# A change to a kernel

A Trainium2 kernel in Tile. Each change is traced through the code before it is run; then its result is given, and at the end why.

## The inputs

From the reference program:

~~~python
kernel_name = 'mk_adj_ffn_d1_adj_256_b60fc5'
~~~

The reference program's inputs, by name, type and shape:

~~~text
x: float32 [4096, 256]
adj: float32 [4096, 4096]
L0_gnn_neigh_W: float32 [256, 256]
L0_gnn_lin_W: float32 [256, 512]
L0_ffn_ln1_w: float32 [256]
L0_ffn_ln2_w: float32 [256]
L0_ffn_wq: float32 [256, 256]
L0_ffn_wk: float32 [128, 256]
L0_ffn_wv: float32 [128, 256]
L0_ffn_wo: float32 [256, 256]
L0_ffn_router_w: float32 [8, 256]
L0_ffn_w1: float32 [8, 682, 256]
L0_ffn_w2: float32 [8, 256, 682]
L0_ffn_w3: float32 [8, 682, 256]
~~~

## The kernel

This version passes the check below. Parts that the changes do not touch are left out, as marked.

~~~python
from contextlib import ExitStack
from itertools import cycle
import concourse.bass as bass
import concourse.tile as tile
from concourse import mybir
from concourse.masks import make_identity, make_causal_mask
from concourse._compat import with_exitstack
F32 = mybir.dt.float32
I32 = mybir.dt.int32
SP = mybir.EngineType.SP
AF = mybir.ActivationFunctionType
ALU = mybir.AluOpType
AX = mybir.AxisListType
PSUM = bass.MemoryType.PSUM
P = 128
N = 4096
C = 256
NB = 8
TB = 4
NH, NKV, HD = 4, 2, 64
HEAD_ORDER = (0, 2, 1, 3)
NE = 8
HID = 682
NF = 5
TAIL = HID - NF * P
T0 = 64
ORDER = (3, 0, 4, 1, 5, 2, 6, 7)
W13 = 2 * NF * P + P
Q = HD // 2
EPS_LN = 1e-5
EPS_RMS = 1e-6
LIMIT = 60.0
GR = 256
SM = 128
NA = -((NE * (GR - 1) - 2 * (N - 512)) // GR)
NW = -((NE * (GR - 1) - 2 * N) // GR)
NG = NW + (2 * N - NW * GR + NE * (SM - 1)) // SM
ALONE = 9
LAST = 3
RARE = 4
NM = NG - RARE
TURNS = list(range(ALONE)) + [
    g for _, g in sorted(
        ((g - first + 0.5) / (end - first), g)
        for first, end in ((ALONE, NW - LAST), (NW, NM)) for g in range(first, end)
    )
# ... lines 47 to 52 stand in the diff
    tc: tile.TileContext,
    x: bass.AP,
    adj: bass.AP,
    neigh_w: bass.AP,
    lin_t: bass.AP,
    wqkv: bass.AP,
    wo_t: bass.AP,
    router_t: bass.AP,
    ln1: bass.AP,
    ln2: bass.AP,
    w13: bass.AP,
    w2: bass.AP,
    cos: bass.AP,
    sin: bass.AP,
    out: bass.AP,
    left_over: bass.AP,
    rare_table: bass.AP,
    rare_mine: bass.AP,
):
    nc = tc.nc
    ctx.enter_context(tc.manual_schedule())
    const = ctx.enter_context(tc.tile_pool(name="const", bufs=1))
    ident = const.tile([P, P], F32, name="ident")
    make_identity(nc, ident)
    tri = const.tile([P, P], F32, name="tri")
    nc.gpsimd.memset(tri, 1.0)
    nc.gpsimd.affine_select(
        out=tri, in_=tri, pattern=[[1, P]], compare_op=ALU.is_gt, fill=0.0,
        base=0, channel_multiplier=-1,
    )
    ones = const.tile([P, P], F32, name="ones")
    nc.gpsimd.memset(ones, 1.0)
    run = [const.tile([P, NE], F32, name=f"run{b}") for b in range(NB + 1)]
    for e in range(NE):
        nc.gpsimd.memset(run[0][:, e : e + 1], float(e * REG))
# ... lines 88 to 99 left out
    cos_l = const.tile([P, TB, HD // 2], F32, name="cos_l")
    sin_l = const.tile([P, TB, HD // 2], F32, name="sin_l")
# ... lines 102 to 109 left out
    qT = [
# ... lines 111 to 125 left out
    def power(dst, src, scale, eps):
        nc.gpsimd.tensor_scalar(dst, src, scale, eps, op0=ALU.mult, op1=ALU.add)
        nc.gpsimd.tensor_tensor(dst, dst, half[:, 0 : dst.shape[1]], op=ALU.pow)
    BOTH = (1.0 + EPS_RMS, EPS_LN * EPS_RMS)
    def normed(dst, b, t, scale):
        nc.vector.tensor_scalar(
            dst, res[b][:, t, :], mv[b][:, t, 0:1], scale, op0=ALU.subtract, op1=ALU.mult
        )
    kv_scope = ExitStack()
    kvp = kv_scope.enter_context(tc.tile_pool(name="kv", bufs=1))
    kT = [kvp.tile([P, 512], F32, name=f"kT{b}") for b in range(NB)]
    vv = [kvp.tile([P, TB, NKV * HD], F32, name=f"vv{b}") for b in range(NB)]
    neighbours = [
        kT[NB - 1].rearrange("p (r i) -> p r i", r=2),
        vv[NB - 1].rearrange("p (r t) c -> p r (t c)", r=2),
# ... lines 141 to 147 left out
        for t, ps in enumerate(banks):
            for c in range(2):
                nc.tensor.matmul(
                    ps[:, 0 : C + 1], neighbours[c][:, r, t * P : (t + 1) * P], m_sb[:, c, :],
                    start=(c == 0), stop=(c == 1),
                )
        deg = pool.tile([P, 2], F32, tag="deg", name=f"deg_{b}_{r}")
        for t, ps in enumerate(banks):
            nc.vector.tensor_scalar_add(deg[:, t : t + 1], ps[:, C : C + 1], 1.0)
        nc.vector.reciprocal(deg, deg)
        for t, ps in enumerate(banks):
            x1 = res[b][:, 2 * r + t, :]
            nc.vector.scalar_tensor_tensor(
                x1, ps[:, 0:C], deg[:, t : t + 1], x1, op0=ALU.mult, op1=ALU.add
            )
    def ratio(pool, b):
        r = pool.tile([P, TB, 1], F32, tag="ratio", name=f"ratio_{b}", bufs=1)
        nc.vector.reciprocal(r, both[b])
        nc.vector.tensor_mul(r, r, rstd[b])
        return r
    def rotated(pool, b, t, hT, pj, ro, r2, cs, sn, unscale):
        for c in range(2):
            nc.tensor.matmul(
                pj[:, 0 : QK + NE], hT[:, c, t * P : (t + 1) * P], wqkv_sb[:, c, 0 : QK + NE],
                start=(c == 0), stop=(c == 1),
            )
        nc.scalar.activation(
            first_lg[b][:, t, :], pj[:, QK : QK + NE], AF.Copy, scale=unscale[:, t]
        )
        qk = pj[:, 0:QK].rearrange("p (h s d) -> p h s d", s=2, d=HD // 2)
        nc.vector.tensor_mul(
            ro.rearrange("p h s d -> p (h s) d"), qk.rearrange("p h s d -> p (h s) d"),
            cs.to_broadcast([P, 12, HD // 2]),
        )
        for s in range(2):
            nc.vector.tensor_mul(
                r2[:, :, s, :], qk[:, :, 1 - s, :], sn.to_broadcast([P, 6, HD // 2])
# ... lines 185 to 190 stand in the diff
        for c in range(2):
            nc.tensor.matmul(
                trf[:, 3, :], hT[:, c, t * P : (t + 1) * P], wqkv_sb[:, c, QK + NE :],
                start=(c == 0), stop=(c == 1),
            )
        for m in range(3):
# ... lines 197 to 203 stand in the diff
        tc.tile_pool(name="gs", bufs=1) as gs,
        tc.tile_pool(name="gx", bufs=2) as gx,
        tc.tile_pool(name="g_tr", bufs=2, space=PSUM) as p_tr,
        tc.tile_pool(name="g_pj", bufs=2, space=PSUM) as p_pj,
        tc.tile_pool(name="g_acc0", bufs=2, space=PSUM) as p_acc0,
        tc.tile_pool(name="g_acc1", bufs=2, space=PSUM) as p_acc1,
    ):
        blocks = {}
        def load_x(b):
            nc.sync.dma_start(res[b], x_blocks[b])
        def load(n):
            if n < NB * NB:
                blocks[n] = adjs.tile([P, TB, 512], F32, tag="a", name=f"a_{n // NB}_{n % NB}")
                nc.sync.dma_start(blocks[n], adj[n // NB, n % NB])
        for h in range(2):
            some = slice(h * TB // 2, (h + 1) * TB // 2)
            nc.sync.dma_start(res[0][:, some], x_blocks[0][:, some])
        wn_sb, l2_sb = qT[4][:, :, 0:C], qT[5][:, :, 0:C]
        nc.scalar.dma_start(wn_sb, neigh_w.rearrange("(c p) o -> p c o", p=P))
        nc.scalar.dma_start(l2_sb, lin_t[C : 2 * C, :].rearrange("(c p) o -> p c o", p=P))
        m_sb = gw.tile([P, 2, C + 1], F32, name="m_sb")
        l1_sb = qT[6][:, :, 0:C]
        nc.scalar.dma_start(l1_sb, lin_t[0:C, :].rearrange("(c p) o -> p c o", p=P))
        wn_less = kT[0].rearrange("p (c o) -> p c o", c=2)
        for n in range(2):
            load_x(1 + n)
            load(n)
        for b in range(3, 6):
            load_x(b)
        tables = {}
        def load_tables(b):
            if b < NB - 1:
                tables[b] = gx.tile([P, 2, 512], F32, tag="tables", name=f"tables_{b}", bufs=1)
            for k, (table, last_sb) in enumerate(((cos, cos_l), (sin, sin_l))):
# ... lines 238 to 252 left out
        def load_rest():
# ... lines 254 to 259 left out
            for j in range(2):
                nc.sync.dma_start(wo_sb[j * HD : (j + 1) * HD, :, 0:C], wo_h[j])
# ... lines 262 to 264 left out
        def scale_rest():
            for c in range(2):
                for at, end, ln in (
                    (0, QK, ln1_sb), (QK, QK + NE, ln2_sb), (QK + NE, 512 + NE, ln1_sb)
                ):
                    w = wqkv_sb[:, c, at:end]
                    nc.scalar.activation(w, w, AF.Copy, scale=ln[:, c : c + 1])
        def bounds():
            ps = p_pj.tile([P, 512], F32, tag="pj", name="p_bounds")
            gram = ps[:, 0 : 3 * HD].rearrange("p (m i) -> p m i", m=3)
            for m in range(3):
                for c in range(2):
                    for j in range(2):
                        head = wqkv_sb[:, c, m * P + j * HD : m * P + (j + 1) * HD]
                        nc.tensor.matmul(
                            gram[j * HD : (j + 1) * HD, m, :], head, head,
                            start=(c == 0), stop=(c == 1), skip_group_check=True,
                        )
            squares = gx.tile([P, HD], F32, tag="rot", name="squares", bufs=1)
# ... lines 284 to 287 left out
        def turn_wo():
            transposed_wo = qT[5][:, :, 0:C]
# ... lines 290 to 295 left out
            nc.scalar.copy(transposed_wo, tr.rearrange("p c j i -> p c (j i)"))
        def router_wo():
            transposed_wo = qT[5][:, :, 0:C]
            ps = p_pj.tile([P, 512], F32, tag="pj", name="p_wo")
# ... lines 300 to 305 left out
            nc.scalar.copy(
                wo_sb[:, :, C:], ps[:, 0 : 2 * NE].rearrange("p (j e) -> p j e", j=2)
            )
        def negate_weights():
            for k in range(2):
                nc.scalar.activation(
                    wn_less[:, k, :], wn_sb[:, k, :], AF.Identity,
                    bias=wn_sb[:, k, C - 1 : C], scale=-1.0,
# ... lines 314 to 316 left out
        def fold(c):
            pm = p_pj.tile([P, 512], F32, tag="pj", name=f"pm_{c}")
# ... lines 319 to 323 left out
            nc.scalar.activation(m_sb[:, c, 0:C], pm[:, :C], AF.Copy, scale=-1.0)
# ... lines 325 to 334 left out
        def transposed(src, dst):
            for h in range(2):
# ... lines 337 to 340 left out
                cols = slice(h * 2 * P, (h + 1) * 2 * P)
                nc.scalar.copy(dst[:, :, cols], tr.rearrange("p c t i -> p c (t i)"))
        turned = {}
        def scales_x(b, at_a_time=TB):
            for t in range(0, TB, at_a_time):
                some = slice(t, t + at_a_time)
                stats(gx, b, range(TB)[some])
                power(rstd[b][:, some], mv[b][:, some, 1:2], 1.0, EPS_LN)
# ... lines 349 to 354 left out
        def turned_x(b):
            turned[b] = qT[b % 4]
            transposed(lambda t, c: g[b][:, t // 2 * 2 + c, t % 2, :], turned[b])
        def halve_x(b):
            nc.scalar.copy(
# ... lines 360 to 368 left out
        sums_at = [
            (
                *(qT[NB - 1][:, c].rearrange("p (k i) -> p k i", k=2) for c in range(2)),
# ... lines 372 to 390 left out
        def features(b):
# ... lines 392 to 394 left out
            for h in range(2):
                pj = p_pj.tile([P, 2, C], F32, tag="pj", name=f"pf_{b}_{h}")
                for t in range(2):
                    for c in range(2):
                        at = (2 * h + t) * P
                        nc.tensor.matmul(
                            pj[:, t, :], fT[:, c, at : at + P], l1_sb[:, c, :],
# ... lines 402 to 404 left out
                nc.vector.tensor_add(x1, x1, pj)
        def aggregate(b, steps):
# ... lines 407 to 413 left out
            for jb in range(NB):
# ... lines 415 to 421 left out
                ):
# ... lines 423 to 430 left out
                    if i == 3:
                        if jb == NB - 1:
                            nc.scalar.copy(u2, p[1])
# ... lines 434 to 447 left out
        def turn_banks(b, r):
            return (
                p_pj.tile([P, 512], F32, tag="pj", name=f"ph_{b}_{r}"),
# ... lines 451 to 456 left out
        def qkv(b):
            made = {}
# ... lines 459 to 463 left out
            def norm():
                made["h0"] = [
                    t.rearrange("p (t c) -> p t c", t=2)
                    for t in (kT[b], vv[b].rearrange("p t c -> p (t c)"))
                ]
                for t in range(TB):
                    nc.vector.tensor_scalar(
                        in_order(made["h0"][t // 2][:, t % 2, :]), in_groups(res[b][:, t, :]),
                        mv[b][:, t, 0:1], both[b][:, t], op0=ALU.subtract, op1=ALU.mult,
                    )
                made["ratio"] = ratio(gx, b)
            def leave():
                for n, h0 in enumerate(made.pop("h0")):
                    nc.sync.dma_start(
                        turning[b % 2][n * 2 * P : (n + 1) * 2 * P].rearrange(
                            "(t p) c -> p t c", p=P
                        ),
                        h0,
                    )
            def fetch():
                made["z"] = qT_all[:, (b + 1) * 1024 : (b + 2) * 1024] if b + 2 < NB else last_z
                squares = turning[b % 2].rearrange("(m i) (g e) -> g i m e", i=Q, g=4)
                for n in range(4):
                    nc.sync.dma_start(
                        made["z"][n * Q : (n + 1) * Q].rearrange("p (m e) -> p m e", e=2 * Q),
                        squares[n],
                    )
            def turn():
                made["hT"] = qT[b]
                z = made.pop("z").rearrange("p (m c d) -> p c m d", c=2, d=Q)
                for c in range(2):
                    nc.vector.transpose(
                        qT[b][:, c, :].rearrange("p (m i) -> p m i", i=Q), z[:, c]
                    )
            def values_and_logits():
                for h in range(2):
                    pj = p_tr.tile([P, 2, 2, P], F32, tag="tr", name=f"pv_{b}_{h}")
                    pj = pj.rearrange("p c t i -> p c (t i)")
                    for i in range(2):
                        at = (2 * h + i) * P
                        for c in range(2):
                            nc.tensor.matmul(
# ... lines 506 to 512 stand in the diff
                            first_lg[b][:, t, :], pj[:, i, 0:NE], AF.Copy,
                            scale=made["ratio"][:, t],
                        )
            def turned_heads(ms):
                pjs = [p_pj.tile([P, 512], F32, tag="pj", name=f"pq_{b}_{m}") for m in ms]
                for m, pj in zip(ms, pjs):
                    for c in range(2):
                        nc.tensor.matmul(
                            pj, wqkv_sb[:, c, m * P : (m + 1) * P], made["hT"][:, c, :],
                            start=(c == 0), stop=(c == 1),
                        )
                for m, pj in zip(ms, pjs):
                    to = kT[b] if m == 2 else qT[b][:, m, :]
                    rot = gx.tile([P, 512], F32, tag="rot", name=f"rot_{b}_{m}", bufs=1)
                    nc.vector.tensor_mul(to, pj, tables[b][:, 0, :])
                    for n in range(4):
                        nc.scalar.activation(
                            rot[n * Q : (n + 1) * Q, :], pj[(n ^ 1) * Q : ((n ^ 1) + 1) * Q, :],
                            AF.Copy, scale=1.0 if n % 2 else -1.0,
                        )
                    nc.gpsimd.tensor_mul(rot, rot, tables[b][:, 1, :])
                    nc.gpsimd.tensor_add(to, to, rot)
            return [
                [scales, lambda: turn_tables(b)], [norm, leave], [],
                [values_and_logits, lambda: turned_heads((2,))], [lambda: turned_heads((0, 1))],
            ], {
                (2, "end"): [fetch], (2, "loaded"): [lambda: spread_tables(b)],
                (3, "end"): [turn],
            }
        scales_x(0, TB // 2)
        for t in range(TB):
            normed_x(0, t)
        idle = p_pj.tile([P, TB, P], F32, tag="pj", name="idle")
        negate_weights()
# ... lines 547 to 587 left out
        nc.scalar.copy(m_late, m_sb)
        load_tables(NB - 1)
    with (
        tc.tile_pool(name="sp", bufs=1) as sp,
        tc.tile_pool(name="eg", bufs=1) as eg,
        tc.tile_pool(name="ex", bufs=2) as ex,
        tc.tile_pool(name="ax", bufs=2) as ax,
        tc.tile_pool(name="a_y", bufs=1, space=PSUM) as p_y,
        tc.tile_pool(name="a_ms", bufs=1, space=PSUM) as p_ms,
    ):
        sc_scope, ctx_h = ExitStack(), ExitStack()
        p_sc0, p_sc1, p_sc2 = (
            sc_scope.enter_context(tc.tile_pool(name=f"a_sc{n}", bufs=bufs, space=PSUM))
# ... lines 601 to 611 left out
        def lend(b, region, after_slots):
            at = b * 1024
            room = {"res": res_all, "qT": qT_all, "late": late}[region][:, at : at + 1024]
            lent.append((slot_now[0] + after_slots, (region, b), room))
        def room_for_probs():
            for known in [k for k in lent if k[0] <= slot_now[0]]:
                lent.remove(known)
                if known[1] not in given_back:
                    ring.insert(0, known[2])
                    homes[id(known[2])] = known[1]
            room = ring.pop(0)
            ring.append(room)
            assert room_of.get(id(room)) not in probs
            return room
        homes, room_of = {}, {}
        lend(3, "late", 0)
        def give_back(keys):
            given_back.update(keys)
            ring[:] = [r for r in ring if homes.get(id(r)) not in given_back]
        p_sc = cycle((p_sc0, p_sc2, p_sc1))
        p_sa = cycle((p_sc0, p_sc2))
        y_banks = [
            pool.tile([P, 512], F32, tag=tag, name=name) for pool, tag, name in (
                (p_sc1, "sc", "y_first"), (p_sc1, "sc", "y_second"), (p_y, "y", "y_third"),
            )
        ]
        y_next = [0]
        def next_bank():
            y_next[0] += 1
            return y_banks[(y_next[0] - 1) % 3]
        def two_banks(name):
            return (
                p_ms.tile([P, 512], F32, tag="ms", name=name), y_banks[y_next[0] % 3],
            )
        latest = []
        def order_of(b):
            whole, (d0, *part) = range(TB * b), range(TB * b, TB * b + TB)
            if not b:
                return [d0, *part]
# ... lines 651 to 657 stand in the diff
        sum_rooms = [
            room.rearrange("p (j i) -> p j i", j=2)
            for room in (
                *(late[:, k * 1024 : (k + 1) * 1024] for k in (5, 4)),
                *(sum_all[:, k * 1024 : (k + 1) * 1024] for k in (0, 1)),
# ... lines 663 to 690 stand in the diff
            off = max(s - TB * b, 0) * P
            pt = probs[b, p, s]
            first, second = order_of(b)[0:2]
            if s == first:
                sums[b, p] = sum_rooms[(2 * ORDER.index(b) + p) % 4]
                if b == 0:
                    nc.vector.tensor_copy(sums[b, p], pt)
                return
            before = probs[b, p, first] if s == second and b else sums[b, p]
            nc.vector.tensor_add(
                sums[b, p][:, :, off:], before[:, :, off:], pt[:, :, : 512 - off]
            )
        def values(b, p, s):
            sb, i = divmod(s, TB)
            off = i * P if sb == b else 0
# ... lines 706 to 719 stand in the diff
            nc.scalar.copy(ys[b, p], first)
            nc.vector.tensor_add(ys[b, p], ys[b, p], second)
        def normalize_pair(b, p):
            den = p_ms.tile([P, 512], F32, tag="ms", name=f"dn_{b}_{p}")
            total = sums.pop((b, p))
            for j in range(2):
                nc.tensor.matmul(
                    den[j * HD : (j + 1) * HD, :], ones[:, 0:HD], total[:, j, :],
                    start=True, stop=True,
                )
            rden = ax.tile([P, 512], F32, tag="rden", name=f"rden_{b}_{p}")
            nc.scalar.copy(rden, den)
            nc.vector.reciprocal(rden, rden)
            nc.vector.tensor_mul(ys[b, p], ys[b, p], rden)
        def denominators(b):
            den = p_ms.tile([P, 512], F32, tag="ms", name=f"dn_{b}")
            for p in range(2):
                total = sums.pop((b, p))
                for j in range(2):
                    h = 2 * p + j
                    nc.tensor.matmul(
                        den[32 * h : 32 * (h + 1), :], ones[:, 0:32], total[:, j, :],
                        start=True, stop=True, skip_group_check=True, tile_position=(0, 32 * h),
                    )
            dens = ax.tile([P, 512], F32, tag="rden", name=f"dens_{b}")
            nc.scalar.copy(dens, den)
            narrow = ax.tile([P, 16], F32, tag="narrow", name=f"narrow_{b}")
            for h in range(NH):
                nc.sync.dma_start(
                    narrow[32 * h : 32 * (h + 1), :],
                    dens[32 * h : 32 * h + 1, :].rearrange("o (k i) -> o k i", i=16),
                )
            narrows[b] = narrow
        def inverted(b):
            narrow = narrows.pop(b)
            nc.vector.reciprocal(narrow, narrow)
            at = ORDER.index(b) % 2
# ... lines 757 to 759 left out
            for p in range(2):
                for j in range(2):
                    h = 2 * p + j
                    nc.sync.dma_start(
                        qT[b][j * HD : (j + 1) * HD, p, :],
                        inverses[at, h : h + 1, :].to_broadcast([HD, 512]),
                    )
        def normalize(b):
            for p in range(2):
                nc.vector.tensor_mul(ys[b, p], ys[b, p], qT[b][:, p, :])
# ... lines 770 to 794 left out
        def residual(b):
# ... lines 796 to 801 left out
            if b == ORDER[-1]:
                free(put, "first sums", "the tokens of the first groups are others")
                join(put, "last x")
        def squared(b, h):
            if h == 0:
                squares[b] = ax.tile([P, TB, 1], F32, tag="ss", name=f"ss_{b}")
            for t in range(2 * h, 2 * h + 2):
                nc.scalar.activation(
                    qT[b][:, 0, 0:C], flats[b][:, t, 0:C], AF.Square, accum_out=squares[b][:, t]
                )
            if h == 1:
                power(squares[b], squares[b], 1.0 / C, EPS_RMS)
                lend(b, "qT", 4)
# ... lines 815 to 825 left out
        def choose(b):
            pr = picks[b][1]
            nc.scalar.activation(pr, pr, AF.Exp)
# ... lines 829 to 858 left out
        def place(b):
            row = flats[b]
            oh1, oh2, m1, m2, den, took = chosen.pop(b)
            k = ORDER.index(b)
# ... lines 863 to 870 left out
            else:
                pls = two_banks(f"pl_{b}")
                for r in range(2):
                    some = slice(r * HP, (r + 1) * HP)
                    for i, w in ((0, tri), (1, ones)):
                        for h in range(2):
                            to = slice(h * HP, (h + 1) * HP)
                            nc.tensor.matmul(
                                pls[r][to, i * n : (i + 1) * n], w[some, to], flat[0][some],
# ... lines 880 to 904 left out
        def scaled(b, t):
# ... lines 906 to 908 left out
            nc.gpsimd.iota(
                row[:, t, C : C + 1].bitcast(I32), pattern=[[0, 1]],
                base=b * 512 + t * P, channel_multiplier=1,
# ... lines 912 to 917 left out
        def scatter(b, t, k):
# ... lines 919 to 929 left out
            if b == ORDER[-1]:
                free(put, "first reads", "the rows of the first groups are others")
# ... lines 932 to 983 left out
        def last_qkv():
            b, made = NB - 1, {}
            turning_l = tc.dram_tile([512, C], F32, name="turning_l")
            z = late[:, LATE_Z : LATE_Z + 1024]
            def norm():
# ... lines 989 to 994 left out
                made["ratio"] = ratio(ax, b)
# ... lines 996 to 1004 left out
            def turn():
                made["hT"] = qT[b]
                parts = z.rearrange("p (m c d) -> p c m d", c=2, d=Q)
                for c in range(2):
                    nc.vector.transpose(
                        qT[b][:, c, :].rearrange("p (m i) -> p m i", i=Q), parts[:, c]
                    )
            def rotate(t, pj):
                room = hTs[t % 2]
                ro, r2 = (
                    room.rearrange("p k i -> p (k i)")[:, k : k + 384].rearrange(
                        "p (h s d) -> p h s d", s=2, d=HD // 2
# ... lines 1017 to 1019 left out
                rotated(
                    ax, b, t, made["hT"], pj, ro, r2,
                    cos_l[:, t, None, :], sin_l[:, t, None, :], made["ratio"],
                )
                made[t] = ro
            def turn_heads(t, bank):
                tr = bank.rearrange("p (c t i) -> p c t i", c=2, t=2)
                heads(ax, b, t, made["hT"], made.pop(t), tr)
# ... lines 1028 to 1050 left out
        def guard():
            six = {}
            def first():
# ... lines 1054 to 1079 left out
            return [first], [None], [second]
        pad = eg.tile([P, ROW], F32, name="pad")
        nc.gpsimd.memset(pad, 0.0)
        nc.gpsimd.iota(
            pad[:, C : C + 1].bitcast(I32), pattern=[[0, 1]], base=N, channel_multiplier=1
        )
        nc.sync.dma_start(lists[NE * REG :, :], pad)
        def step_iota(name, n, first, step):
            t = eg.tile([P, n], F32, name=name)
            nc.gpsimd.iota(
                t, pattern=[[step, n]], base=first, channel_multiplier=0,
# ... lines 1091 to 1096 left out
        base = eg.tile([P, NE + 1], F32, name="base")
        nc.gpsimd.iota(
            base, pattern=[[REG, NE + 1]], base=0, channel_multiplier=0,
# ... lines 1100 to 1104 left out
        def make_table(b, whole, g0, n):
# ... lines 1106 to 1109 left out
            nc.vector.tensor_sub(left, run[b], base[:, 0:NE])
# ... lines 1111 to 1130 left out
            nc.vector.tensor_sub(skip, base[:, 1 : NE + 1], base[:, 0:NE])
# ... lines 1132 to 1136 left out
            skips = eg.tile([P, n, NE], F32, tag="skips", name="skips" + k)
            nc.vector.tensor_mul(skips, past, skip[:, None, :].to_broadcast([P, n, NE]))
            first = eg.tile([P, n, 1], F32, tag="first", name="first" + k)
            nc.vector.tensor_reduce(first, skips, AX.X, ALU.add)
            ff = first.rearrange("p g o -> p (g o)")
            nc.vector.scalar_tensor_tensor(
                ff, ff, base[:, 0:1], starts[size][:, 0:n], op0=ALU.add, op1=ALU.add
# ... lines 1144 to 1155 left out
            if whole:
# ... lines 1157 to 1159 left out
                nc.vector.scalar_tensor_tensor(
                    base[:, 0:NE], left, float(size), base[:, 0:NE], op0=ALU.mult, op1=ALU.add
# ... lines 1162 to 1176 left out
        def write_pads():
            for e in range(NE):
# ... lines 1179 to 1181 left out
                free(put, "first reads", "the rows of the first groups come before the list's end")
# ... lines 1183 to 1213 left out
        def loaded(i, get):
            if i < NA:
                free(get, "late writes", "the rows of the first groups are whole by then")
                join(get, "first reads")
# ... lines 1218 to 1258 left out
        def begin_inputs():
# ... lines 1260 to 1264 left out
            for h in range(n):
                nc.scalar.copy(in_groups(tokens[:, h]), in_order(listed[:, h]))
# ... lines 1267 to 1273 left out
            for c in range(2):
                nc.scalar.activation(
                    xT[:, c, :], tr[:, c].rearrange("p h i -> p (h i)"), AF.Copy,
                    scale=ln2_sb[:, c : c + 1],
# ... lines 1278 to 1287 left out
        def scale_inputs(k):
            xT = room_for_inputs(k)
            for c in range(2):
                nc.scalar.activation(
                    xT[:, c, :].rearrange("p (m i) -> p m i", i=Q), turned_of[k][:, c],
                    AF.Copy, scale=ln2_sb[:, c : c + 1],
# ... lines 1294 to 1318 left out
        def sums13(k):
# ... lines 1320 to 1326 left out
            for n, name in enumerate(("S1", "S2", "S4")):
                m[name] = rooms13[SPLIT13.index(k) % 2][:, n]
# ... lines 1329 to 1334 left out
        def sums_x(k, turned):
            xT = inputs_of[TURNS[k]]
            room = kT[6 + SPLIT13.index(k) % 2].rearrange("p (n i) -> p n i", n=4)
# ... lines 1338 to 1352 left out
        def hidden_seven(k, step, behind, pending=None):
# ... lines 1354 to 1356 left out
            room_x = (
                qT_all[:, 2 * (2 * W13) + W2 :] if SPLIT13.index(k) % 2
# ... lines 1359 to 1366 left out
            for n, (k0, k1) in enumerate(((0, NF - 1), (NF - 1, NF))):
                q = Part()
                q.chunks = range(k0, k1)
                q.rows = slice(k0, k1)
# ... lines 1371 to 1385 left out
            def product(q, bank, left, right, first=False):
                for n, c in enumerate(q.chunks):
                    nc.tensor.matmul(
                        bank[:, n, :], m[left][:, c, :], m[right],
                        start=first and n == 0, stop=True, skip_group_check=True,
                    )
            def copied(dst, q, bank):
                nc.scalar.copy(dst, bank[:, 0 : len(q.chunks), :])
# ... lines 1394 to 1462 left out
        def split(k, hT):
# ... lines 1464 to 1468 left out
            for n, s in enumerate(("S1", "S2", "S4")):
                m[s] = kT[SEVEN.index(k) % 2 * 3 + n][:, 0 : 3 * P].rearrange("p (j i) -> p j i", j=3)
# ... lines 1471 to 1477 left out
        def sums2(k):
# ... lines 1479 to 1485 left out
            for n, s in enumerate(("T1", "T2", "T4")):
                m[s] = vv[SEVEN.index(k) % 2 * 3 + n][:, 0:3, :]
# ... lines 1488 to 1493 left out
        def seven_products(k):
# ... lines 1495 to 1513 left out
            c = [vv[6 + k % 2].rearrange("p (r h) o -> p r h o", r=2)[:, r] for r in range(2)]
            u2 = u4 = c[0][:, 1]
            u3 = c[1][:, 1]
            nc.scalar.copy(u2, p[1])
# ... lines 1518 to 1525 left out
        def hidden(k, step=None, behind=None):
# ... lines 1527 to 1530 left out
            early = behind in turned_of
            if early:
                scale_inputs(behind)
            for q in range(0, NF + 1, 2):
# ... lines 1535 to 1561 left out
                if q == 0 and behind is not None:
                    for j in turns_in.pop(k, []):
                        turn(j)
                    if not early:
# ... lines 1566 to 1577 left out
        def combine(k):
# ... lines 1579 to 1598 left out
            def products(h):
                cols = slice(h * P, (h + 1) * P)
                for q in range(NF + 1):
                    nc.tensor.matmul(
                        ps[h if last else 0][:, h, :],
                        hT[:, q, cols], w2_sb[:, q, :], start=(q == 0), stop=(q == NF),
# ... lines 1605 to 1611 left out
            for h in range(n):
                if last:
                    products(h)
                if seven or n == 1:
                    nc.scalar.activation(
                        y[:, h, :],
                        done[h].rearrange("p h o -> p (h o)") if seven else ps[0][:, h, :],
                        AF.Copy, scale=gt[:, h],
# ... lines 1620 to 1635 left out
                if i < NA:
                    free(put, "last x", "the tokens of the first groups are others")
                    join(put, "first sums")
# ... lines 1639 to 1653 left out
        keys = [(b, p, s) for b in ORDER for p in range(2) for s in order_of(b)]
        PLACES = len(keys) // 2
        later = {}
        taken = {n // 2 for n, (b, p, s) in enumerate(keys) if s == order_of(b)[-1]}
# ... lines 1658 to 1675 left out
        for n, (b, p, s) in enumerate(keys[:-1]):
            if s == order_of(b)[-1]:
# ... lines 1678 to 1688 left out
        later.setdefault(end - 12, []).append(
            lambda: give_back([("qT", b) for b in range(NB)]
# ... lines 1691 to 1699 left out
        for n, (b, p, s) in enumerate(keys):
            for m in range(scored, min(n + LEAD + (s == order_of(b)[0]) + 1, len(keys))):
# ... lines 1702 to 1712 left out
            if s == order_of(b)[-1]:
# ... lines 1714 to 1789 left out
):
    nc = tc.nc
    const = ctx.enter_context(tc.tile_pool(name="y_const", bufs=1))
    sb = ctx.enter_context(tc.tile_pool(name="y_sb", bufs=2))
# ... lines 1794 to 1797 left out
    columns = const.tile([P, P], F32, name="y_columns")
    tiles = const.tile([P, N // P], F32, name="y_tiles")
    for t, n in ((columns, 1), (tiles, P)):
        nc.gpsimd.iota(
            t, pattern=[[n, t.shape[-1]]], base=0, channel_multiplier=0,
# ... lines 1803 to 1812 left out
    for i in range(RARE):
        at = entry(table[0:1, 0, i : i + 1], NE * REG)
        r = sb.tile([P, ROW], F32, tag="r", name=f"y_rows_{i}")
        nc.sync.dma_start(r, lists[bass.ds(at, P), :])
        e = entry(table[0:1, 1, i : i + 1], NE - 1)
        w13_sb = sb.tile([P, 2, W13], F32, tag="w13", name=f"y_w13_{i}")
        nc.sync.dma_start(w13_sb, w13[bass.ds(e, 1)].rearrange("o p c w -> p (o c) w"))
        w2_sb = sb.tile([P, NF + 1, C], F32, tag="w2", name=f"y_w2_{i}")
        nc.sync.dma_start(w2_sb, w2[bass.ds(e, 1)].rearrange("o p k c -> p (o k) c"))
        x2 = sb.tile([P, 2, 4, Q], F32, tag="x2", name=f"y_x2_{i}")
        nc.vector.tensor_copy(x2, r[:, 0:C].rearrange("p (g c d) -> p c g d", g=4, c=2))
        tr = p_y.tile([P, 2, P], F32, tag="y", name=f"y_tr_{i}")
        xT = sb.tile([P, 2, P], F32, tag="xT", name=f"y_xT_{i}")
        for c in range(2):
            nc.tensor.transpose(tr[:, c, :], x2[:, c].rearrange("p g d -> p (g d)"), ident)
            nc.scalar.activation(
                xT[:, c, :], tr[:, c, :], AF.Copy, scale=ln2_sb[:, c : c + 1]
            )
        hT = sb.tile([P, NF + 1, P], F32, tag="hT", name=f"y_hT_{i}")
# ... lines 1832 to 1839 left out
        for q in range(NF):
            h1, h3 = product(2 * q), product(2 * q + 1)
            si = sb.tile([P, P], F32, tag="si", name=f"y_si_{i}_{q}")
# ... lines 1843 to 1845 left out
        si = sb.tile([P, P], F32, tag="si", name=f"y_si_{i}_t")
# ... lines 1847 to 1850 left out
        ps = p_y.tile([P, C], F32, tag="y", name=f"y_ye_{i}")
        for q in range(NF + 1):
            rows = slice(0, P) if q < NF else slice(T0, T0 + TAIL)
# ... lines 1854 to 1856 left out
        pick = sb.tile([P, NE], F32, tag="pick", name=f"y_pick_{i}")
        nc.vector.tensor_mul(pick, r[:, C + 1 : ROW], mine[:, i, :])
        gt = sb.tile([P, 1], F32, tag="gt", name=f"y_gt_{i}")
        nc.vector.tensor_reduce(gt, pick, AX.X, ALU.add)
        y = const.tile([P, C], F32, name=f"y_y_{i}")
        nc.vector.tensor_scalar(y, ps, gt, None, op0=ALU.mult)
        ys.append(y)
        number = sb.tile([P, 1], F32, tag="number", name=f"y_number_{i}")
# ... lines 1865 to 1868 left out
    for t in range(N // P):
        ps = p_y.tile([P, C], F32, tag="y", name=f"y_add_{t}")
        for i in range(RARE):
            mask = sb.tile([P, P], F32, tag="mask", name=f"y_mask_{t}_{i}")
            nc.vector.tensor_scalar(
                mask, columns, numbers[i][:, t : t + 1], None, op0=ALU.is_equal
            )
            nc.tensor.matmul(ps, mask, ys[i], start=(i == 0), stop=(i == RARE - 1))
        o = sb.tile([P, C], F32, tag="o", name=f"y_o_{t}")
# ... lines 1878 to 1898 left out
):
    nc = tc.nc
    const = ctx.enter_context(tc.tile_pool(name="z_const", bufs=1))
# ... lines 1902 to 1917 left out
    qT = [const.tile([P, 2, 512], F32, name=f"z_qT{b}") for b in range(NB)]
# ... lines 1919 to 1935 left out
    def rms_scale(pool, src, b):
# ... lines 1937 to 1941 left out
        nc.scalar.activation(rr, ss, AF.Sqrt, bias=eps_rms, scale=1.0 / C)
# ... lines 1943 to 1946 left out
    kvp = kv_scope.enter_context(tc.tile_pool(name="z_kv", bufs=1))
    kT = [kvp.tile([P, 512], F32, name=f"z_kT{b}") for b in range(NB)]
    vv = [kvp.tile([P, TB, NKV * HD], F32, name=f"z_vv{b}") for b in range(NB)]
    with (
        tc.tile_pool(name="z_gw", bufs=1) as gw,
        tc.tile_pool(name="z_adjs", bufs=4) as adjs,
        tc.tile_pool(name="z_gx", bufs=2) as gx,
        tc.tile_pool(name="z_g_acc", bufs=4, space=PSUM) as p_acc,
        tc.tile_pool(name="z_g_tr", bufs=2, space=PSUM) as p_tr,
        tc.tile_pool(name="z_g_pj", bufs=2, space=PSUM) as p_pj,
    ):
# ... lines 1958 to 1971 left out
        cos_sb = gw.tile([P, NB * TB, HD // 2], F32, name="z_cos_sb")
        nc.scalar.dma_start(cos_sb, cos.rearrange("(t p) d -> p t d", p=P))
        sin_sb = gw.tile([P, NB * TB, HD // 2], F32, name="z_sin_sb")
# ... lines 1975 to 1979 left out
        for c in range(2):
            pm = p_pj.tile([P, 512], F32, tag="pj", name=f"z_pm_{c}")
# ... lines 1982 to 1988 left out
        def transposed(src, dst, scale):
            for h in range(2):
# ... lines 1991 to 1996 left out
                cols = slice(h * 2 * P, (h + 1) * 2 * P)
                if scale is None:
                    nc.scalar.copy(dst[:, :, cols], tr.rearrange("p c t i -> p c (t i)"))
                else:
                    for c in range(2):
                        nc.scalar.activation(
                            dst[:, c, cols], tr[:, c].rearrange("p t i -> p (t i)"),
                            AF.Copy, scale=scale[:, c : c + 1],
                        )
        def features(b):
# ... lines 2007 to 2013 left out
            for t in range(TB):
                pj = p_pj.tile([P, 512], F32, tag="pj", name=f"z_pf_{b}_{t}")
                for c in range(2):
                    nc.tensor.matmul(
                        pj, fT[:, c, t * P : (t + 1) * P], ml_sb[:, c, :],
                        start=(c == 0), stop=(c == 1),
                    )
                nc.scalar.copy(g[b][:, t, 0:C], pj[:, 0:C])
                nc.vector.tensor_add(res[b][:, t, :], res[b][:, t, :], pj[:, C : 2 * C])
# ... lines 2023 to 2042 left out
        def qkv(b):
# ... lines 2044 to 2054 left out
            for t in range(TB):
                pj = p_pj.tile([P, 512], F32, tag="pj", name=f"z_pq_{b}_{t}")
                for c in range(2):
                    nc.tensor.matmul(
                        pj, hT[:, c, t * P : (t + 1) * P], wqkv_sb[:, c, :],
                        start=(c == 0), stop=(c == 1),
                    )
                nc.scalar.copy(vv[b][:, t, :], pj[:, 384:512])
                qk = pj[:, 0:384].rearrange("p (h s d) -> p h s d", s=2, d=HD // 2)
                cs = cos_sb[:, b * TB + t, None, :]
                sn = sin_sb[:, b * TB + t, None, :]
                ro = gx.tile([P, 6, 2, HD // 2], F32, tag="ro", name=f"z_ro_{b}_{t}")
                r2 = gx.tile([P, 6, 2, HD // 2], F32, tag="r2", name=f"z_r2_{b}_{t}")
                nc.vector.tensor_mul(
                    ro.rearrange("p h s d -> p (h s) d"),
                    qk.rearrange("p h s d -> p (h s) d"),
                    cs.to_broadcast([P, 12, HD // 2]),
                )
                for s in range(2):
                    nc.vector.tensor_mul(
                        r2[:, :, s, :], qk[:, :, 1 - s, :], sn.to_broadcast([P, 6, HD // 2])
# ... lines 2076 to 2080 left out
                trf = tr.rearrange("p a b i -> p (a b) i")
                for m in range(3):
                    nc.tensor.transpose(trf[:, m, :], rof[:, m * P : (m + 1) * P], ident)
                nc.scalar.copy(qT[b][:, :, t * P : (t + 1) * P], trf[:, 0:2, :])
                nc.vector.tensor_copy(kT[b][:, t * P : (t + 1) * P], trf[:, 2, :])
# ... lines 2086 to 2092 left out
    with (
        tc.tile_pool(name="z_sp", bufs=4) as sp,
        tc.tile_pool(name="z_ax", bufs=2) as ax,
        tc.tile_pool(name="z_a_sc", bufs=3, space=PSUM) as p_sc,
        tc.tile_pool(name="z_a_tr", bufs=2, space=PSUM) as p_tr,
        tc.tile_pool(name="z_a_av", bufs=2, space=PSUM) as p_av,
        tc.tile_pool(name="z_a_ms", bufs=1, space=PSUM) as p_ms,
    ):
        probs, dens, avs, ys, flats = {}, {}, {}, {}, {}
        n_copies = [0]
        def scores(t, p):
# ... lines 2104 to 2109 left out
            for sb in range(b + 1):
                w = 512 if sb < b else (tt + 1) * P
                pss = []
                for j in range(2):
                    ps = p_sc.tile([P, 512], F32, tag="sc", name=f"z_sc_{t}_{p}_{j}_{sb}")
                    hd = slice(j * HD, (j + 1) * HD)
                    nc.tensor.matmul(
                        ps[:, :w], qT[b][hd, p, tt * P : (tt + 1) * P], kT[sb][hd, :w],
# ... lines 2118 to 2120 left out
                whole = w if sb < b else w - P
                for j in range(2):
                    if whole:
                        nc.vector.tensor_scalar(
                            s_sb[j][:, sb * 512 : sb * 512 + whole], pss[j][:, :whole],
                            HD ** -0.5, None, op0=ALU.mult, op1=ALU.max,
                            accum_out=mx[j][:, n : n + 1],
                        )
                    if sb == b:
                        diag = s_sb[j][:, t * P : (t + 1) * P]
                        nc.vector.scalar_tensor_tensor(
                            diag, pss[j][:, whole:w], HD ** -0.5, mask,
# ... lines 2133 to 2137 left out
            for j in range(2):
# ... lines 2139 to 2141 left out
                nc.scalar.activation(
                    s_sb[j][:, : (t + 1) * P], s_sb[j][:, : (t + 1) * P], AF.Exp,
# ... lines 2144 to 2146 left out
        def values(t, p):
            b, tt = divmod(t, TB)
            if p == 0:
                avs[t] = p_av.tile([P, NH, HD], F32, tag="av", name=f"z_av_{t}")
            s_sb = probs.pop((t, p))
            units = [(j, sb) for j in range(2) for sb in range(b + 1)]
            pts = {}
            def transposes(u):
                j, sb = u
                k = TB if sb < b else tt + 1
                tr = p_tr.tile([P, TB, P], F32, tag="tr", name=f"z_trp_{t}_{p}_{j}_{sb}")
                for i in range(k):
                    s = sb * TB + i
                    nc.tensor.transpose(tr[:, i, :], s_sb[j][:, s * P : (s + 1) * P], ident)
                pt = ax.tile([P, TB, P], F32, tag="pt", name=f"z_pt_{t}_{p}_{j}_{sb}", bufs=3)
                if n_copies[0] % 5 < 3:
                    nc.scalar.copy(pt[:, :k, :], tr[:, :k, :])
                else:
                    nc.vector.tensor_copy(pt[:, :k, :], tr[:, :k, :])
                n_copies[0] += 1
                pts[u] = pt
            def products(u):
                j, sb = u
                pt = pts.pop(u)
                for i in range(TB if sb < b else tt + 1):
                    s = sb * TB + i
                    nc.tensor.matmul(
                        avs[t][:, p + 2 * j, :], pt[:, i, :],
                        vv[sb][:, i, j * HD : (j + 1) * HD],
# ... lines 2176 to 2182 left out
            if p == 1:
                if tt == 0:
                    ys[b] = ax.tile([P, TB, NH, HD], F32, tag="y", name=f"z_y_{b}", bufs=1)
                rden = ax.tile([P, NH, 1], F32, tag="rden", name=f"z_rden_{t}")
                nc.vector.reciprocal(rden, dens.pop(t)[:, :, None])
                nc.vector.tensor_mul(
                    ys[b][:, tt], avs.pop(t), rden.to_broadcast([P, NH, HD])
                )
        def project(b):
# ... lines 2192 to 2195 left out
            for h in range(2):
# ... lines 2197 to 2202 left out
                yT = ax.tile([P, 2, 2, P], F32, tag="pt", name=f"z_yT_{b}_{h}", bufs=3)
                nc.scalar.copy(yT, tr)
# ... lines 2205 to 2221 left out
        def route(b):
            x2 = flats.pop(b)
            flatT = qT[b]
            for h in range(2):
# ... lines 2226 to 2231 left out
                for c in range(2):
                    nc.scalar.activation(
                        flatT[:, c, h * 2 * P : (h + 1) * 2 * P],
                        tr[:, c].rearrange("p t i -> p (t i)"),
                        AF.Copy, scale=ln2_sb[:, c : c + 1],
# ... lines 2237 to 2252 left out
            nc.scalar.activation(pr, pr, AF.Exp)
# ... lines 2254 to 2292 left out
        for n in sorted(later):
# ... lines 2294 to 2296 left out
    with (
        tc.tile_pool(name="z_ew", bufs=2) as ew,
        tc.tile_pool(name="z_ex", bufs=2) as ex,
        tc.tile_pool(name="z_e_h", bufs=6, space=PSUM) as p_h,
        tc.tile_pool(name="z_e_y", bufs=2, space=PSUM) as p_y,
    ):
# ... lines 2303 to 2309 left out
        def hidden(e, b):
            w13_sb = weights[e][0]
            hT = ex.tile([P, NF + 1, 512], F32, tag="hT", name=f"z_hT_{e}_{b}")
            def product(m):
                ps = p_h.tile([P, 512], F32, tag="h", name=f"z_h_{e}_{b}_{m}")
                for c in range(2):
                    nc.tensor.matmul(
                        ps, w13_sb[:, c, m * P : (m + 1) * P], qT[b][:, c, :],
# ... lines 2318 to 2333 left out
        def combine(e, b, hT):
            w2_sb = weights[e][1]
            for h in range(2):
                ps = p_y.tile([P, 2, C], F32, tag="y", name=f"z_ye_{e}_{b}_{h}")
                for t in range(2):
                    cols = slice((2 * h + t) * P, (2 * h + t + 1) * P)
                    for k in range(NF + 1):
                        rows = slice(0, P) if k < NF else slice(T0, T0 + TAIL)
                        nc.tensor.matmul(
                            ps[:, t, :], hT[rows, k, cols], w2_sb[rows, k, :],
# ... lines 2344 to 2354 left out
        before = None
# ... lines 2356 to 2379 left out
def _rope_tables():
    import numpy as np
    inv_freq = 1.0 / 10000.0 ** (np.arange(0, HD, 2, dtype=np.float32) / HD)
    freqs = np.outer(np.arange(N, dtype=np.float32), inv_freq)
    return np.cos(freqs).astype(np.float32), np.sin(freqs).astype(np.float32)
def _layout(i):
# ... lines 2386 to 2388 left out
    wq = i["L0_ffn_wq"].reshape(NH, HD, C)[list(HEAD_ORDER)].reshape(NH * HD, C)
# ... lines 2390 to 2440 left out
~~~

## The check

Each version is built for the chip and then run in the instruction-level simulator with its race detector on. The run must end, and the outputs must be finite and agree with the reference within bounds. A version can fail by a data race, a semaphore race, a deadlock, NaN or inf, wrong values, a read of memory that it has not written, or a refusal by the build. The simulator fills memory that was never written with NaN and refuses most reads of bytes that still belong to an earlier tile. Tile gives a tile its slot at its first write; tiles of one tag take their slots in the order in which the code first writes them, while other ready work may be reordered; a deadlock over slots is found when the kernel is built.

## Change 1, to the kernel above

~~~diff
--- before.py
+++ after.py
@@ -47,6 +47,9 @@
 ] + list(range(NW - LAST, NW)) + list(range(NM, NG))
 REG = N + SM
 ROW = C + 1 + NE
+HP = P // 2
+def key_half(t, k):
+    return slice((k ^ t % 2) * HP, ((k ^ t % 2) + 1) * HP)
 @with_exitstack
 def fast_kernel(
     ctx: ExitStack,
@@ -185,6 +188,12 @@
             )
         nc.gpsimd.tensor_sub(ro[:, :, 0, :], ro[:, :, 0, :], r2[:, :, 0, :])
         nc.gpsimd.tensor_add(ro[:, :, 1, :], ro[:, :, 1, :], r2[:, :, 1, :])
+    def value_rows(b, t, made):
+        if t % 2 == 0:
+            nc.scalar.copy(vv[b][:, t, :], made)
+        else:
+            for k in range(2):
+                nc.scalar.copy(vv[b][k * HP : (k + 1) * HP, t, :], made[key_half(t, k)])
     def heads(pool, b, t, hT, ro, tr):
         rof = ro.rearrange("p h s d -> p (h s d)")
         trf = tr.rearrange("p a b i -> p (a b) i")
@@ -197,7 +206,7 @@
             nc.tensor.transpose(trf[:, m, :], rof[:, m * P : (m + 1) * P], ident)
         nc.scalar.copy(qT[b][:, :, t * P : (t + 1) * P], trf[:, 0:2, :])
         nc.scalar.copy(kT[b][:, t * P : (t + 1) * P], trf[:, 2, :])
-        nc.scalar.copy(vv[b][:, t, :], trf[:, 3, :])
+        value_rows(b, t, trf[:, 3, :])
     with (
         tc.tile_pool(name="gw", bufs=1) as gw,
         tc.tile_pool(name="adjs", bufs=3) as adjs,
@@ -506,7 +515,8 @@
                                 pj[:, i, 0 : NE + P], made["hT"][:, c, at : at + P],
                                 wqkv_sb[:, c, QK:], start=(c == 0), stop=(c == 1),
                             )
-                    nc.scalar.copy(vv[b][:, 2 * h : 2 * h + 2, :], pj[:, :, NE : NE + P])
+                    for i in range(2):
+                        value_rows(b, 2 * h + i, pj[:, i, NE : NE + P])
                     for i in range(2):
                         t = 2 * h + i
                         nc.scalar.activation(
@@ -651,7 +661,6 @@
             return [
                 *whole[:-2], part[0], whole[-2], part[1], whole[-1], part[2], d0,
             ]
-        HP = P // 2
         probs, sums, accs, ys, flats, chosen, squares, picks, narrows = ({} for _ in range(9))
         puts = []
         sum_all = ax.tile([P, 2 * 1024], F32, name="sum_all", bufs=1)
@@ -663,28 +672,43 @@
             )
         ]
         inverses = tc.dram_tile([2, NH, 512], F32, name="inverses")
+        passed = {(r, c): 0 for r in range(2) for c in range(2)}
+        def in_turn(columns):
+            order = sorted(passed, key=lambda q: (passed[q], q[1], q[0]))
+            for q in order:
+                passed[q] += columns(*q)
+            return order
+        def narrowed(b, s):
+            if s // TB != b:
+                return 0, 0
+            late_half = 1 - s % 2
+            return tuple(HP if k == late_half else 0 for k in range(2))
         def scores(b, p, s):
             sb, i = divmod(s, TB)
             off = i * P if sb == b else 0
             w = 512 - off
             ps = next(p_sa).tile([P, 2, 512], F32, tag="sc", name=f"sc_{b}_{p}_{s}")
-            for k in range(2):
-                for j in range(2):
-                    hd = slice(j * HD, (j + 1) * HD)
-                    nc.tensor.matmul(
-                        ps[k * HP : (k + 1) * HP, j, :w],
-                        kT[sb][hd, i * P + k * HP : i * P + (k + 1) * HP], qT[b][hd, p, off:],
-                        start=True, stop=True,
-                    )
+            skips = narrowed(b, s)
+            for j, k in in_turn(lambda j, k: w - skips[k]):
+                hd = slice(j * HD, (j + 1) * HD)
+                nc.tensor.matmul(
+                    ps[k * HP : (k + 1) * HP, j, skips[k] : w],
+                    kT[sb][hd, i * P :][:, key_half(i, k)], qT[b][hd, p, off + skips[k] :],
+                    start=True, stop=True,
+                )
             room = room_for_probs()
             room_of[id(room)] = b, p, s
             pt = room.rearrange("p (j i) -> p j i", j=2)
             nc.scalar.activation(pt[:, :, :w], ps[:, :, :w], AF.Exp, scale=HD ** -0.5)
             if sb == b:
-                nc.gpsimd.affine_select(
-                    out=pt[:, :, 0:P], in_=pt[:, :, 0:P], pattern=[[0, 2], [1, P]],
-                    compare_op=ALU.is_ge, fill=0.0, base=0, channel_multiplier=-1,
-                )
+                for some, first in (
+                    [(slice(0, P), 0)] if i % 2 == 0
+                    else [(slice(k * HP, (k + 1) * HP), (1 - k) * HP) for k in range(2)]
+                ):
+                    nc.gpsimd.affine_select(
+                        out=pt[some, :, 0:P], in_=pt[some, :, 0:P], pattern=[[0, 2], [1, P]],
+                        compare_op=ALU.is_ge, fill=0.0, base=-first, channel_multiplier=-1,
+                    )
             probs[b, p, s] = pt
             latest[:] = [pt]
         def totals(b, p, s):
@@ -706,14 +730,14 @@
             pt = probs.pop((b, p, s))
             if s == order_of(b)[0]:
                 accs[b, p] = next_bank(), next_bank()
-            for k in range(2):
-                some = slice(k * HP, (k + 1) * HP)
-                for j in range(2):
-                    hd = slice(j * HD, (j + 1) * HD)
-                    nc.tensor.matmul(
-                        accs[b, p][k][hd, off:], vv[sb][some, i, hd], pt[some, j, : 512 - off],
-                        start=(s == order_of(b)[0]), stop=(s == order_of(b)[-1]),
-                    )
+            skips = narrowed(b, s) if s != order_of(b)[0] else (0, 0)
+            for k, j in in_turn(lambda k, j: 512 - off - skips[k]):
+                some, hd = slice(k * HP, (k + 1) * HP), slice(j * HD, (j + 1) * HD)
+                nc.tensor.matmul(
+                    accs[b, p][k][hd, off + skips[k] :], vv[sb][some, i, hd],
+                    pt[some, j, skips[k] : 512 - off],
+                    start=(s == order_of(b)[0]), stop=(s == order_of(b)[-1]),
+                )
         def unload(b, p):
             ys[b, p] = ax.tile([P, 512], F32, tag=f"yT{p}", name=f"yT_{b}_{p}")
             first, second = accs.pop((b, p))
~~~

### Trace

1. Hunks in order.
 - Module level: `HP = P // 2` moves up and `key_half(t, k)` is new.
 - `value_rows(b, t, made)`: ScalarE copies from PSUM into `vv[b][:, t, :]`, with halves exchanged when t is odd.
 - `heads`: its `vv` copy now goes through `value_rows`.
 - `values_and_logits`: one copy over two t becomes one `value_rows` call per i.
 - The local `HP` goes away.
 - `passed`, `in_turn`, `narrowed` are new. `scores` reorders its four matmuls, narrows some outputs in the "sc" PSUM tile, takes keys by half, and splits `affine_select` for odd i.
 - `values`: the matmuls into the two `accs` banks are reordered and narrowed.

2. `HP` and `key_half`. Could a use of `HP` come before its definition? The module-level line runs at import, and `place(b)` and the other closures find it as a global. With t even, `k ^ 0 = k`, so the halves are 0:64 and 64:128. With t odd they exchange: k=0 gives 64:128, k=1 gives 0:64. The bounds are right.

3. `value_rows`. For odd t, `vv[b][k * HP : (k + 1) * HP, t, :]` takes `made[key_half(t, k)]`, so output partitions 0:64 take input partitions 64:128 and the reverse. Is a ScalarE copy with different input and output start partitions legal? The kernel already does this in `rot[n * Q : (n + 1) * Q, :]` from `pj[(n ^ 1) * Q : ...]`, also on ScalarE out of PSUM, and partitions 0 and 64 are quadrant starts. Shapes: `vv[b]` is [128, 4, 128], so each slice is [64, 128]. In `values_and_logits`, `pj[:, i, NE : NE + P]` is [128, 128] of columns 8:136, written by the matmul into `pj[:, i, 0 : NE + P]`. Every row of `vv[b][:, t]` is written: t = 0 and 2 by one copy, t = 1 and 3 by two.

4. Key order in `scores`. Do probabilities and values agree on which partition holds which key? The stationary operand is `kT[sb][hd, i * P :][:, key_half(i, k)]`, 64 columns, and goes to partitions `k * HP`. TB is 4, so s % 2 equals i % 2 and t % 2. For odd i, partition 0 holds key 64, and `vv` holds value row 64 there as well. The sum over keys in the denominators does not depend on their order. The permutation is consistent.

5. `in_turn`. For the first call all counts are 0, so the sort key (count, c, r) gives (0,0), (1,0), (0,1), (1,1). `scores` reads these as (j, k), `values` as (k, j); both mean row tile, column tile. The lambdas are called at once, so late binding does no harm. Can two row tiles meet in one bank? In `scores`, row tile j writes `ps[..., j, ...]`, and each j is 512 fp32, one 2 KiB bank. In `values`, row tile k writes `accs[b, p][k]`, its own bank. Any order of the four keeps row tiles in different banks, which meets the Trainium skill's PSUM rule that different row tiles must not access one bank at the same time.

6. `narrowed` in numbers. For b = 3 (`ORDER[0]`), s = 0 has s // 4 = 0 ≠ 3, so (0, 0). s = 12: late_half = 1, so skips = (0, 64). s = 13: late_half = 0, skips = (64, 0). s = 15: late_half = 0, w = 512 - 384 = 128, output columns 64:128 for k = 0. For s = 12, partitions 64:128 hold keys 64..127 of the block, and queries 0..63 may not see them. For s = 13, partitions 0:64 hold the later keys by the exchange. The skipped square is exactly the masked one.

7. Mask. For odd i, k = 0 has first = 64, base -64: query - 64 - channel ≥ 0; k = 1 has base 0. This is right if the channel counts from the slice's start partition; the printed lines do not settle that, and the arithmetic is written for that meaning. Partitions 64:128 are `some` for k = 1, a legal quadrant start.

8. `values` narrowing. `accs[b, p][k][hd, off + skips[k] :]` against `pt[some, j, skips[k] : 512 - off]`: for s = 13, off = 128, k = 0: 192:512 is 320 columns, and 64:384 is 320. Does an accumulation start on a short range? `skips` is (0, 0) at `s == order_of(b)[0]`, so the start matmul covers its whole range, for b = 0 s = 0 with 512 columns. Later skips only omit zero products. The last s being short leaves the remaining columns with their sums. This place holds.

9. Who writes what `scores` reads back? The tile is `ps = next(p_sa).tile([P, 2, 512], ...)`, new for each (b, p, s). Its writers are the four matmuls into `ps[k * HP : (k + 1) * HP, j, skips[k] : w]`. Its reader is `nc.scalar.activation(pt[:, :, :w], ps[:, :, :w], AF.Exp, ...)`, unchanged, from column 0 on all 128 partitions.
 - s = 0, b = 3: skips (0, 0), all 512 columns on both halves written; the read is covered.
 - s = 12: k = 1 writes columns 64:512 only. `ps[64:128, j, 0:64]` is written by nothing for j = 0 and 1. Exp reads 0:512 there.
 - s = 15: k = 0 writes 64:128; `ps[0:64, j, 0:64]` is unwritten, and Exp reads 0:128.

10. Is that hole closed elsewhere? No memset or other write to `ps` stands between allocation and Exp. `start=True` does not help: the Trainium skill's PSUM page says `first_mm` clears bits and not data, and bytes the matmul does not write keep their old contents. The later `affine_select` overwrites `pt[.., 0:P]` with 0.0 in the masked area, so stale numbers would not reach the result; but it works on `pt` after Exp has read `ps`. The slot's former owner is an earlier "sc" tile (b = 3 scores s = 0..9 and more before s = 12), so the 64 × 64 square per bank still belongs to that tile, and the simulator refuses such a read. Were a slot fresh, the square would be NaN, still an unwritten read.

11. Does any schedule avoid it? The missing writes are fixed by the code and occur on every diagonal s, for every b and p, so ordering does not matter. In the former version both k wrote `:w`, which covered the read.

12. Weighing. The value permutation, bank use and accumulation hold up on the printed lines; the mask base rests on channel counting. The one certain fault is the Exp read of `ps[:, :, :w]` over columns 0:64 of the late half, which no instruction writes in that tile. It is met first at the first diagonal block of b = 3, before the mask can hide it. The forecast is a refused read of memory still holding another tile's data.

Verdict before the run: it reads memory that it has not written, or goes out of bounds (chance of passing: 7 in 100).

### Result

The version read memory that it had not written, or went out of bounds.

~~~text
RuntimeError: Attempt to read data for psum tensor sc_3_0_13_3025 (id: 149) accessed memory that's potentially conflicting with
  - sc_3_0_8_2999 (line 690, id: 147)
~~~

## Trying a fix

Steps 9 and 10 found this fault. The refused tile, `sc_3_0_13`, is b = 3, p = 0, s = 13, issued before s = 12 because `order_of` puts `d0` last. There off = 128, w = 384 and skips = (64, 0), so `ps[0:64, :, 0:64]` is unwritten; `sc_3_0_8` is the slot's earlier owner.

~~~diff
--- before.py
+++ after.py
@@ -700,5 +700,13 @@
             room_of[id(room)] = b, p, s
             pt = room.rearrange("p (j i) -> p j i", j=2)
-            nc.scalar.activation(pt[:, :, :w], ps[:, :, :w], AF.Exp, scale=HD ** -0.5)
+            for some, skip in (
+                [(slice(k * HP, (k + 1) * HP), skips[k]) for k in range(2)] if sb == b
+                else [(slice(0, P), 0)]
+            ):
+                nc.scalar.activation(
+                    pt[some, :, skip:w], ps[some, :, skip:w], AF.Exp, scale=HD ** -0.5
+                )
+            if sb == b:
+                nc.vector.memset(pt[(1 - i % 2) * HP : (2 - i % 2) * HP, :, 0:HP], 0.0)
             if sb == b:
                 for some, first in (
~~~

Each half of a diagonal Exp now starts where its matmul starts, so no unwritten PSUM is read. VectorE zeroes the skipped square of `pt` before `affine_select`, `totals` and the first `values` of b = 0 read it. No tile is added. Risks are one more ScalarE and one VectorE instruction per diagonal block in a hand-ordered schedule, and the odd blocks' mask, still resting on channels counted from the slice's start. Chance of passing: 81 in 100.

The patched version passed the check.

The pass confirms that starting each half of a diagonal Exp at its own skip, with VectorE zeroing the skipped square of `pt`, removes the unwritten read; the patched version was not run on a chip. This cures the fault and keeps the narrowed matmuls. It gives up the single Exp per diagonal block and adds a memset. `affine_select` fills the same square with 0.0 before `totals` and `values` read `pt`, so the memset only gives `affine_select` a written input there. No run tested the split Exp without the memset.

## Why change 1 failed

The rule comes from the check: most reads of bytes that still belong to an earlier tile are refused, this Exp's among them. Writing part of a new tile does not make the rest of it readable. The passing kernel's matmuls wrote `:w` on both halves, so `ps[:, :, :w]` in the Exp read only columns that its own tile had received.

On a chip only the checker objects, by the code: the failing version's `affine_select` fills that square with 0.0 before later readers use `pt` (not run). The PSUM page says unwritten bytes keep their old data, so the stale read raises nothing by itself.

The trace in hindsight. Step 9 decided it, finding the square no matmul writes while Exp reads from column 0; step 10 closed the escape through `start=True` and named an earlier "sc" tile as its holder. The recounted widths hold: 384 for s = 13, 128 for s = 15, 320 against 320 in `values`.

Step 12 speaks of the first diagonal block of b = 3 without naming it; by `order_of` it is s = 13, not the s = 12 that step 9 takes as its example.

Step 7 left open whether channels count from the slice's start. The failing run stops before it could settle this. The patched version keeps that mask, with `base=-first` equal to 0 on partitions 64:128 of odd blocks, and its values pass, which agrees with counting from the slice's start. The slot's depth stands in left-out lines, so step 10's owner was inferred, and the message confirms an "sc" tile.

To carry over. When a change narrows the region that matmuls write in a PSUM tile, compare each reader's partitions and columns with the union of the writes; a mask applied after the read does not cover the gap.
